# A change to a kernel

A Trainium2 kernel in raw Bass. Each change is traced through the code before it is run; then its result is given, and at the end why.

## The inputs

From the reference program:

~~~python
kernel_name = 'mk_prb_d1_jaxref_r8_1df775'
_drawn_inputs = setup_inputs
def setup_inputs(seed: int=0):
    np.random.seed(seed)
    _w = jnp.asarray
    def _L0_attn_setup():
        import jax, jax.numpy as jnp
        import numpy as np
        B, T, D, H = (4, 256, 128, 16)
        HD = D // H
        EPS = 1e-05
        NEG = 10000000000.0
        key = jax.random.key(seed)
        k1, k2, k3 = jax.random.split(key, 3)
        return {'target': jax.random.normal(k1, (B, T, D), dtype=jnp.float32), 'w_qkv': jax.random.normal(k2, (D, 3 * D), dtype=jnp.float32) * 0.02, 'w_proj': jax.random.normal(k3, (D, D), dtype=jnp.float32) * (0.02 / np.sqrt(24.0)), 'b_proj': jnp.zeros((D,), dtype=jnp.float32), 'ln_gamma': jnp.ones((D,), dtype=jnp.float32), 'ln_beta': jnp.zeros((D,), dtype=jnp.float32)}
    _L0_attn_in = _L0_attn_setup()
    def _L0_ffn_setup():
        import jax, jax.numpy as jnp
        import numpy as np
        E, D, MULT, K = (8, 128, 4, 2)
        B, S = (4, 256)
        H = MULT * D
        key = jax.random.key(seed)
        k0, k1, k2, k3 = jax.random.split(key, 4)
        x = jax.random.normal(k0, (B, S, D), dtype=jnp.float32)
        Wr = jax.random.normal(k1, (E, D), dtype=jnp.float32) * D ** (-0.5)
        W1 = jax.random.normal(k2, (E, D, H), dtype=jnp.float32) * D ** (-0.5)
        b1 = jnp.zeros((E, H), dtype=jnp.float32)
        W2 = jax.random.normal(k3, (E, H, D), dtype=jnp.float32) * H ** (-0.5)
        b2 = jnp.zeros((E, D), dtype=jnp.float32)
        return {'x': x, 'Wr': Wr, 'W1': W1, 'b1': b1, 'W2': W2, 'b2': b2}
    _L0_ffn_in = _L0_ffn_setup()
    _d = {'L0_attn_target': _L0_attn_in['target'], 'L0_attn_w_qkv': _L0_attn_in['w_qkv'], 'L0_attn_w_proj': _L0_attn_in['w_proj'], 'L0_attn_b_proj': _L0_attn_in['b_proj'], 'L0_attn_ln_gamma': _L0_attn_in['ln_gamma'], 'L0_attn_ln_beta': _L0_attn_in['ln_beta'], 'L0_ffn_Wr': _L0_ffn_in['Wr'], 'L0_ffn_W1': _L0_ffn_in['W1'], 'L0_ffn_b1': _L0_ffn_in['b1'], 'L0_ffn_W2': _L0_ffn_in['W2'], 'L0_ffn_b2': _L0_ffn_in['b2']}
    _x0 = _d['L0_attn_target']
    _d['L0_attn_target'] = jax.random.normal(jax.random.fold_in(jax.random.key(seed), 1), (32, 256, 128), dtype=_x0.dtype)
    del _x0
    return _d
def setup_inputs(seed=0):
    import zlib
    import numpy as np
    out = dict(_drawn_inputs(seed))
    spreads = {'L0_attn_b_proj': (0.0, 0.1),
     'L0_attn_ln_gamma': (1.0, 0.2),
     'L0_attn_ln_beta': (0.0, 0.1),
     'L0_ffn_b1': (0.0, 0.544),
     'L0_ffn_b2': (0.0, 0.371)}
    factors = {'L0_attn_w_qkv': 8.0, 'L0_attn_w_proj': 8.0}
    for name, (base, spread) in spreads.items():
        noise = np.random.default_rng([zlib.crc32(name.encode()), seed]).standard_normal(out[name].shape)
        drawn = base * np.exp(spread * noise) if base else spread * noise
        out[name] = jnp.asarray(drawn.astype(out[name].dtype))
    for name, factor in factors.items():
        out[name] = (out[name] * factor).astype(out[name].dtype)
    return out
~~~

## The kernel

This version passes the check below. Parts that the changes do not touch are left out, as marked.

~~~python
from contextlib import ExitStack
import concourse.bass as bass
from concourse import mybir
F32 = mybir.dt.float32
F16 = mybir.dt.float16
BF16 = mybir.dt.bfloat16
I32 = mybir.dt.int32
U32 = mybir.dt.uint32
ALU = mybir.AluOpType
ACT = mybir.ActivationFunctionType
AX = mybir.AxisListType
P = 128
def attention_and_moe(nc, x, w_qkv, w_proj, b_proj, gamma, beta, w_router, w1, b1, w2, b2, out):
    B, T, D = x.shape
    E, _, HID = w1.shape
    H = 16
    HD = D // H
    QT = T // P
    NT = B * QT
    HC = HID // P
    G, J = 4, 4
# ... lines 22 to 27 left out
    S = 2 * P
    NS = B * T * 2 // S + E
    SW = D + 5
    NOWHERE = float(1 << 29)
    CHUNKS = 4
    TC = NT // CHUNKS
    assert D == P and QT == 2 and HD == 8 and G * J == H and ROWS == 4 * HD
    ctx = ExitStack()
    with ctx:
        def sb(name, shape, dt=F32):
            return ctx.enter_context(nc.sbuf_tensor(name, shape, dt))
        def sem(name):
            return ctx.enter_context(nc.semaphore(name))
# ... lines 41 to 44 left out
        xn_rows = sb("xn_rows", [P, NT, SW])
# ... lines 46 to 50 left out
        wqkv = sb("wqkv", [P, 3 * D])
        wp = sb("wp", [P, D])
        w16 = sb("w16", [P, 2, 3 * D], F16)
        wr = sb("wr", [E, D])
# ... lines 55 to 58 left out
        beta_bc = sb("beta_bc", [P, D])
# ... lines 60 to 62 left out
        mean = sb("mean", [P, NT])
# ... lines 64 to 72 left out
        q_diag = sb("q_diag", [P, 2, G, J, T], F16)
        v_aug = sb("v_aug", [P, 2, QT, H, 32])
        shift = sb("shift", [P, QT, J, G])
        shift_T = sb("shift_T", [H, T], F16)
        probs = sb("probs", [P, 6, 2 * 512])
# ... lines 78 to 83 left out
        st2 = sb("st2", [P, QT, 6])
        mv2 = sb("mv2", [P, QT, 2])
        rstd2 = sb("rstd2", [P, QT])
# ... lines 87 to 93 stand in the diff
        red = sb("red", [P, NT])
        best = sb("best", [P, 2, NT], BF16)
        order = sb("order", [P, E])
        order16 = sb("order16", [P, E], BF16)
        after16 = sb("after16", [P, P], BF16)
        ones16 = sb("ones16", [P, P], BF16)
        one_rows = sb("one_rows", [P, P], F16)
        ones = sb("ones", [P, NT])
        padded = sb("padded", [P, E])
# ... lines 103 to 108 left out
        FIELDS = UNROLL + 2
# ... lines 110 to 136 left out
        LC = NT // LAST_CHUNKS
        parts = xn_rows[:, :, :].rearrange("p t d -> p (t d)")[:, 0:NT * D].rearrange("p (b t d) -> p b t d", b=PART_BUFS, d=2 * D)
        wide = [ctx.enter_context(nc.psum_tensor(f"wide{i}", [P, 1024], F32)) for i in range(2)]
# ... lines 140 to 145 stand in the diff
        var_ready = sem("var_ready")
        rstd_ready = sem("rstd_ready")
        moments_ready = sem("moments_ready")
# ... lines 149 to 159 left out
        filled = {n: sem(f"filled_{n}") for n in ("wide0", "wide1", "maxA", "maxB", "head", "misc")}
        emptied = {n: sem(f"emptied_{n}") for n in filled}
        piece_loaded = [sem(f"piece_loaded{u}") for u in range(2)]
        piece_high = sem("piece_high")
# ... lines 164 to 176 left out
        offset_ready = sem("offset_ready")
# ... lines 178 to 182 left out
        exp_router = sem("exp_router")
        route = sem("route")
# ... lines 185 to 201 left out
        placed = [sem(f"placed{u}") for u in range(DEST_BUFS)]
        parts_loaded = [sem(f"parts_loaded{u}") for u in range(PART_BUFS)]
        parts_added = sem("parts_added")
# ... lines 205 to 211 stand in the diff
            ("head", "o1", FINISH), ("maxA", "m2", MAXIMA), ("maxB", "m3", MAXIMA),
            ("misc", "v", MAXIMA), ("maxA", "m4", MAXIMA), ("wide0", "s0", SOFT),
            ("maxB", "m5", MAXIMA), ("wide1", "s1", SOFT), ("misc", "oT0", FINISH),
# ... lines 215 to 222 stand in the diff
        assert (TAIL - STAGES + 1) % 2 == 0
        SCORES = [(0, (0,)), (0, (1,)), (1, (0, 1)), (0, (2,)), (0, (3,)), (1, (2, 3))]
        def has(s, stage):
            return 0 <= s - stage < B if isinstance(s, int) else True
# ... lines 227 to 253 left out
        def steps(eng, step, after=((), ()), first_tile=None, written_out=False):
# ... lines 255 to 274 left out
        def tiles(eng, step, load=True, experts=None, begun=0):
# ... lines 276 to 286 left out
        def hides(s):
            return 1 <= s <= NS if isinstance(s, int) else True
        def pieces(s):
            if not isinstance(s, int):
                return ()
            return [i for i in range(PIECES) if s == TAIL + i + (i == PIECES - 1)]
        def sends(s, what):
            if s < TAIL:
# ... lines 295 to 301 stand in the diff
            w, at = 2 * (2 * i // PIECES) + low, 2 * HID * (i % (PIECES // 2))
            return w_parts[:, w, at:at + 2 * HID]
# ... lines 304 to 317 stand in the diff
            return bank[TRANSPOSED[g % 3]]
        def part_of_group(g, w):
            return xnT16[:, 2 * g:2 * g + 2, w, :]
        def wait_normed(eng, g):
            if g < ACT_GROUPS:
                eng.wait_ge(normed_act, g + 1)
            else:
                eng.wait_ge(normed_dve, g - ACT_GROUPS + 1)
        block = ctx.enter_context(nc.Block())
        @block.sync
        def _(sp):
            xt = x.rearrange("b (t p) d -> p (b t) d", p=P)
            for c in range(2 * CHUNKS):
                cols = slice(c * TC // 2, (c + 1) * TC // 2)
                sp.dma_start(x_all[:, cols, :], xt[:, cols, :]).then_inc(x_loaded[c], 16)
# ... lines 333 to 354 left out
            def step(s, par):
                for i in pieces(s):
                    if i >= 2:
                        sp.wait_ge(piece_low, i - 1)
                        load_piece(i)
                if has(s, MAXIMA):
                    b = s - MAXIMA
                    if has(s - 1, SOFT):
                        name, before = use(s - 1, "s5")
                        sp.wait_ge(filled[name], before + 1)
                    sp.wait_ge(rows_stored, b * 16 + 16)
                    sp.nop(nofuse=True)
                    load_half(b, 1 - par, 1)
                if isinstance(s, int) and s == MAXIMA:
                    fill_slots()
                if has(s, PROJECT):
                    made(sp, s, "qk")
                    sp.nop(nofuse=True)
                    sp.wait_ge(qk_high_ready, s + 1)
                    sp.nop(nofuse=True)
                    sp.dma_start(qk_rows[par, :, :, :, :].rearrange("c p t q -> p c (t q)"),
                                 split[:, :, :].rearrange("p (c t) q -> p c (t q)", c=2)).then_inc(rows_stored, 16)
                    if has(s, SOFT):
                        name, before = use(s, "s2")
                        sp.wait_ge(filled[name], before + 1)
                    sp.wait_ge(rows_stored, s * 16 + 16)
                    sp.nop(nofuse=True)
                    load_half(s, par, 0)
                if has(s, MAXIMA):
                    b = s - MAXIMA
                    made(sp, s, "shift")
                    sp.nop(nofuse=True)
# ... lines 387 to 395 stand in the diff
            sp.wait_ge(packing, EXPERTS_PACKED)
            def tile(s, k, experts):
# ... lines 398 to 400 left out
                later(sp, xg_used, s * 2 - 6, beyond(s, 3))
                sp.nop(nofuse=True)
                sp.dma_start(xg[:, quad, :, :], x_slots[bass.ds(s * S, S), :].rearrange("(t p) d -> p t d", p=P)).then_inc(xg_loaded[quad], 16)
            tiles(sp, tile, load=False)
            for u in range(DEST_BUFS):
                sp.wait_ge(placed[u], 32 * (NS // DEST_BUFS))
            both = parts_dram[0:2 * B * T, :].rearrange("(t p c) d -> p t (c d)", p=P, c=2)
            for c in range(LAST_CHUNKS):
                if c >= PART_BUFS:
                    sp.wait_ge(out_ready, c - PART_BUFS + 1)
                sp.dma_start(parts[:, c % PART_BUFS, :, :], both[:, LC * c:LC * (c + 1), :]).then_inc(parts_loaded[c % PART_BUFS], 16)
        @block.gpsimd
        def _(pool):
# ... lines 414 to 430 left out
            pool.affine_select(out=ident16[:, :], in_=ident16[:, :], compare_op=ALU.not_equal, fill=MASKED, base=0,
                               pattern=[[-1, P]], channel_multiplier=1).then_inc(consts, 1)
            pool.affine_select(out=mask16[:, :], in_=mask16[:, :], compare_op=ALU.is_ge, fill=-MASKED, base=0,
                               pattern=[[-1, P]], channel_multiplier=1).then_inc(consts, 1)
            pool.affine_select(out=after16[:, :], in_=after16[:, :], compare_op=ALU.is_gt, fill=-1.0, base=0,
                               pattern=[[1, P]], channel_multiplier=-1).then_inc(consts, 1)
            pool.iota(order[:, :], pattern=[[-1, E]], base=E, channel_multiplier=0,
                      allow_small_or_imprecise_dtypes=True).then_inc(consts, 1)
            pool.iota(tile_start[:, :], pattern=[[S, NS]], base=0, channel_multiplier=0,
                      allow_small_or_imprecise_dtypes=True).then_inc(consts, 1)
            pool.iota(xn_rows[:, :, D + 1], pattern=[[2 * P, NT]], base=0, channel_multiplier=2,
                      allow_small_or_imprecise_dtypes=True).then_inc(consts, 1)
            pool.memset(xn_rows[:, :, D + 3], 1.0).then_inc(consts, 1)
            pool.iota(minus_row[:, :], pattern=[[0, 1]], base=0, channel_multiplier=-1,
                      allow_small_or_imprecise_dtypes=True).then_inc(consts, 1)
            pool.iota(spare_row[:, :], pattern=[[P, NS * 2]], base=2 * B * T, channel_multiplier=1,
                      allow_small_or_imprecise_dtypes=True).then_inc(consts, 1)
# ... lines 448 to 470 stand in the diff
                                            in_=xn_rows[:, t, :], in_offset=None).then_inc(sent[t % 2], 16)
            def mask(s, u):
# ... lines 473 to 475 left out
                part = probs[:, u, :].rearrange("p (j q) -> p j q", q=width)[:, :, 0:P]
                pool.affine_select(out=part, in_=part, compare_op=ALU.is_ge, fill=0.0, base=0,
                                   pattern=[[0, n], [1, P]], channel_multiplier=-1).then_inc(probs_ready, 1)
            def sums(s):
                b = s - FINISH
                if has(s - 1, FINISH):
                    made(pool, s - 1, "proj")
                pool.tensor_tensor(xpb[:, :, :], xn_all[:, bass.ds(b * QT, QT), :],
                                   bproj_bc[:, :].rearrange("p (o d) -> p o d", o=1).to_broadcast([P, QT, D]), ALU.add).then_inc(xpb_ready, 1)
# ... lines 485 to 491 stand in the diff
                    for t in sends(s, what):
# ... lines 493 to 498 stand in the diff
                    pool.tensor_tensor(rstd2[:, :], mv2[:, :, 1], half[:, 0:QT], ALU.pow).then_inc(rstd2_ready, 1)
            steps(pool, step, written_out=True)
            def tile(s, k, experts):
                if second(s):
# ... lines 503 to 505 left out
                    for t in range(2):
                        pool.indirect_dma_start(out=parts_dram, out_offset=bass.IndirectOffsetOnAxis(ap=dest[:, of, t:t + 1].bitcast(U32), axis=0),
                                                in_=y[:, of % Y_BUFS, t, :], in_offset=None).then_inc(placed[of], 16)
# ... lines 509 to 521 stand in the diff
            def high_group(g):
                act.wait_ge(xnT_filled, g + 1)
                act.activation(part_of_group(g, 0), transposed(g)[:, :].rearrange("p (b q) -> p b q", b=2), ACT.Copy).then_inc(x_high, 1)
            def exp_of_logits():
                act.wait_ge(less_top, 2)
                act.activation(prob[:, :, :], prob[:, :, :], ACT.Exp, scale=1.0 / ROUTER_SCALE).then_inc(exp_router, 1)
                act.activation(top[:, 1, :], top[:, 1, :], ACT.Exp, scale=1.0 / ROUTER_SCALE).then_inc(exp_router, 1)
            def copy(s, what, dst, cols, rows=P, scale=1.0):
                ps, empty = full(act, s, what)
                act.activation(dst, ps[0:rows, 0:cols], ACT.Copy, scale=scale).then_inc(empty, 1)
# ... lines 532 to 537 stand in the diff
                        pass
                    elif what == "qk":
                        ps, _ = full(act, s, what)
                        later(act, rows_stored, s * 16, beyond(s, 0))
                        act.activation(split[:, 0:5:4, :], ps[:, :].rearrange("p (c q) -> p c q", c=2), ACT.Copy).then_inc(qk_hi_ready, 1)
                    elif what == "v":
# ... lines 544 to 549 stand in the diff
                        act.activation(o_T[:, 2 * half_:2 * half_ + 2, :], ps[:, :], ACT.Copy).then_inc(empty, 1)
                    elif what == "onT":
                        copy(s, what, o_nT[:, :], T)
                    elif what == "shift":
# ... lines 554 to 562 stand in the diff
                    act.activation(hT[:, par, c, :], wide[par][:, S * c:S * (c + 1)], ACT.Gelu,
                                   bias=b1_all[:, bass.ds(e, 1), c:c + 1].rearrange("p a b -> p (a b)")).then_inc(h_ready, 1)
            def high_hidden(s, par, half_):
                cs = slice(HC // 2 * half_, HC // 2 * (half_ + 1))
                act.wait_ge(h_ready, s * HC + HC // 2 * (half_ + 1))
                act.activation(hT_parts[:, par, 0, cs, :], hT[:, par, cs, :], ACT.Copy).then_inc(h_high, 1)
            def tile(s, k, experts):
# ... lines 570 to 573 left out
                if first(s):
                    act.wait_ge(xg_T_filled, s + 1)
                    act.activation(xgT[:, par, 0, :], bank[("maxA", "misc")[par]][:, 0:S], ACT.Copy).then_inc(xg_T_high, 1)
# ... lines 577 to 614 left out
        def _(dve):
# ... lines 616 to 624 left out
            def low_group(g):
                dve.wait_ge(x_high, g + 1)
                V.tensor_tensor(part_of_group(g, 1), transposed(g)[:, :].rearrange("p (b q) -> p b q", b=2), part_of_group(g, 0),
                                ALU.subtract).then_inc(x_low, 1)
            def low_router():
                dve.wait_ge(wr_high, 1)
                V.scalar_tensor_tensor(out=wr16[:, 1, :], in0=bank["head"][:, 0:E], scalar=ROUTER_SCALE, in1=wr16[:, 0, :],
                                       op0=ALU.mult, op1=ALU.subtract).then_inc(wr_low, 1)
            def tiles_moments(begin, end):
                for t in range(begin, end):
                    if t % 8 == 0:
                        dve.wait_ge(x_loaded[t // 8], 16)
                    V.bn_stats(stats[:, t, :], x_all[:, t, :]).then_inc(prep, 1)
            prep_count = 2
            def moments(c):
                nonlocal prep_count
                begin, end = MOMENTS[c]
                cols = slice(begin, end)
                prep_count += end - begin
                dve.wait_ge(prep, prep_count)
                me, mo, se, so = (stats[:, cols, k] for k in (1, 4, 2, 5))
                V.tensor_tensor(dev[:, cols], me, mo, ALU.subtract).then_inc(prep, 1)
                V.tensor_tensor(var[:, cols], se, so, ALU.add).then_inc(prep, 1)
                V.tensor_tensor(mean[:, cols], me, mo, ALU.add).then_inc(prep, 1)
                dve.wait_ge(prep, prep_count + 1)
                V.tensor_tensor(dev[:, cols], dev[:, cols], dev[:, cols], ALU.mult).then_inc(prep, 1)
                dve.wait_ge(prep, prep_count + 4)
                V.scalar_tensor_tensor(out=var[:, cols], in0=dev[:, cols], scalar=D / 4.0, in1=var[:, cols],
                                       op0=ALU.mult, op1=ALU.add).then_inc(prep, 1)
                dve.wait_ge(prep, prep_count + 5)
                V.scalar_tensor_tensor(out=var[:, cols], in0=var[:, cols], scalar=1.0 / D, in1=eps[:, 0:end - begin],
                                       op0=ALU.mult, op1=ALU.add).then_inc(var_ready, 1)
                prep_count += 5
            def offsets(c):
                cols = slice(*MOMENTS[c])
                dve.wait_ge(rstd_ready, c + 1)
                V.scalar_tensor_tensor(out=offset[:, cols], in0=mean[:, cols], scalar=-0.5, in1=rstd[:, cols],
                                       op0=ALU.mult, op1=ALU.mult).then_inc(moments_ready, 1)
            route_count = 0
            def then(ins):
                nonlocal route_count
                route_count += 1
                ins.then_inc(route, 1)
                dve.wait_ge(route, route_count)
# ... lines 669 to 672 left out
            def picks():
# ... lines 674 to 676 left out
                for c in range(2):
# ... lines 678 to 683 left out
                    if c == 0:
                        then(V.scalar_tensor_tensor(out=others[:, :, :].rearrange("p t e -> p (t e)"),
                                                    in0=pick16[:, 0, :, :].rearrange("p t e -> p (t e)"), scalar=-FAR,
                                                    in1=wide[0][:, 0:NT * E], op0=ALU.mult, op1=ALU.add))
                assert route_count == ROUTE_PICKED + 1, route_count
            def places():
# ... lines 690 to 724 stand in the diff
                packing_count += 1
                ins.then_inc(packing, 1)
                dve.wait_ge(packing, packing_count)
            def pack_experts():
                dve.wait_ge(slots_filled, 256)
                then_pack(V.tensor_tensor(past[:, :, :], tile_start[:, :].rearrange("p (t o) -> p t o", o=1).to_broadcast([P, NS, E]),
# ... lines 731 to 733 left out
                for j in range(FIELDS):
                    u, place = divmod(j, FIELDS // 2)
# ... lines 736 to 768 left out
            def add_and_measure(s):
# ... lines 770 to 772 left out
                V.tensor_tensor(x2[:, :, :], ps[:, 0:QT * D].rearrange("p (t d) -> p t d", t=QT), xpb[:, :, :], ALU.add).then_inc(empty, 1)
# ... lines 774 to 781 left out
                V.tensor_scalar(mv2[:, :, 1], mv2[:, :, 1], LN_EPS, None, ALU.add).then_inc(mv2_ready, 1)
            def last(s):
                b = s - LAST
                for t in range(QT):
# ... lines 786 to 791 stand in the diff
                    V.scalar_tensor_tensor(out=mine, in0=y2[:, t, :], scalar=rstd2[:, t:t + 1], in1=mine,
                                           op0=ALU.mult, op1=ALU.add).then_inc(res_ready, 1)
            def step(s, par):
                for _, what, stage_ in USES:
                    if not has(s, stage_):
                        pass
                    elif what[0] == "m":
                        maximum(s, int(what[1:]))
                    elif what == "qk":
                        low_parts(s)
                    elif what[:2] == "oT":
                        normalise(s, int(what[2:]))
                        if what == "oT1" and isinstance(s, int) and s == B + 1:
                            split_b2()
                    elif what == "proj":
                        for i in pieces(s - 1) if isinstance(s, int) else ():
                            low_piece(i)
# ... lines 809 to 814 stand in the diff
                dve.wait_ge(piece_high, i + 1)
                V.tensor_tensor(part_of(i, 1), piece[i % 2], part_of(i, 0), ALU.subtract).then_inc(piece_low, 1)
            def split_b2():
# ... lines 818 to 822 left out
                V.scalar_tensor_tensor(out=b2_parts[0:2, :, :], in0=b2_high[0:2, :, :], scalar=minus_row[:, :], in1=b2_twice[:, :, :],
                                       op0=ALU.mult, op1=ALU.add).then_inc(b2_ready, 1)
            def low_hidden(s, par, half_):
# ... lines 826 to 832 left out
                V.tensor_tensor(hT_parts[:, par, 1, cs, :], hT[:, par, cs, :], hT_parts[:, par, 0, cs, :],
                                ALU.subtract).then_inc(h_parts_ready, 1)
            def tile(s, k, experts):
                quad = k % 4
                par = quad % 2
                if first(s):
                    dve.wait_ge(xg_loaded[quad], (s - quad) * 4 + 16)
                    V.scalar_tensor_tensor(out=chosen[:, k, :, :], in0=xg[:, quad, :, D + 4:D + 5].to_broadcast([P, 2, 2]),
                                           scalar=padded_experts[:, bass.ds(s + 2, 1)], in1=xg[:, quad, :, D + 2:D + 4],
                                           op0=ALU.not_equal, op1=ALU.mult).then_inc(choosing, 1)
                    dve.wait_ge(choosing, s + 1)
                    V.tensor_tensor(chosen[:, k, :, :], chosen[:, k, :, :], xg[:, quad, :, D:D + 2], ALU.add).then_inc(xg_used, 1)
                    dve.wait_ge(xg_T_high, s + 1)
                    V.tensor_tensor(xgT[:, par, 1, :], bank[("maxA", "misc")[par]][:, 0:S], xgT[:, par, 0, :], ALU.subtract).then_inc(xg_T_ready, 1)
                    later(dve, placed[k], (s - k) * 4, beyond(s, DEST_BUFS - 1))
                    dve.wait_ge(xg_used, s * 2 + 1)
                    V.tensor_tensor(dest[:, k, :], chosen[:, k, :, 1], spare_row[:, bass.ds(s * 2, 2)], ALU.min).then_inc(xg_used, 1)
# ... lines 850 to 892 stand in the diff
                mine = parts[:, c % PART_BUFS, :, :]
                here = x_all[:, LC * c:LC * (c + 1), :]
                dve.wait_ge(parts_loaded[c % PART_BUFS], 16 * (c // PART_BUFS + 1))
                V.tensor_tensor(mine[:, :, 0:D], mine[:, :, 0:D], mine[:, :, D:2 * D], ALU.add).then_inc(parts_added, 1)
                dve.wait_ge(parts_added, c + 1)
                V.tensor_tensor(here, here, mine[:, :, 0:D], ALU.add).then_inc(out_ready, 1)
# ... lines 899 to 905 stand in the diff
            def router(g):
                pe.wait_ge(x_low, g + 1)
                for t in range(4 * g, 4 * g + 4):
                    for n_, (xp, wp_) in enumerate(PRODUCTS):
                        last = M(logits[:, t, :], xnT16[:, t // 2, xp, P * (t % 2):P * (t % 2 + 1)], wr16[:, wp_, :],
                                 start=(n_ == 0), stop=(n_ == 2), skip_group_check=True)
                if g == GROUPS - 1:
# ... lines 913 to 921 stand in the diff
                b = s - SOFT
                def scores(u):
# ... lines 924 to 926 left out
                    if kt == 0:
                        for h2 in range(2):
                            last = M(ps[:, 512 * h2:512 * (h2 + 1)], keys[:, gs[0], :],
                                     q_diag[:, par, gs[0], 2 * h2:2 * h2 + 2, :], start=True, stop=True)
                    else:
                        for n_, g in enumerate(gs):
                            last = M(ps[:, 512 * n_:512 * (n_ + 1)], keys[:, g, :],
                                     q_diag[:, par, g, :, P:T], start=True, stop=True)
                    last.then_inc(fill_, 1)
# ... lines 936 to 946 left out
                def values(half_, of, count):
# ... lines 948 to 950 left out
                    for n_ in range(2):
                        g = 2 * half_ + n_
                        for kt in range(QT):
                            for j in range(J):
# ... lines 955 to 959 left out
                                last = M(dst, v_aug[:, of, kt, J * g + j, :], p_, start=(kt == 0), stop=(kt == 1),
                                         skip_group_check=True)
                    last.then_inc(fill_, 1)
                def project_qk():
                    ps, fill_ = room(pe, s, "qk")
                    for c in range(2):
                        for n_, (wp_, xp) in enumerate(PRODUCTS):
                            last = M(ps[:, T * c:T * (c + 1)], w16[:, wp_, D * c:D * (c + 1)],
                                     xnT16[:, bass.ds(s, 1), xp, :].rearrange("p a q -> p (a q)"), start=(n_ == 0), stop=(n_ == 2))
                    last.then_inc(fill_, 1)
                def project_v():
                    ps, fill_ = room(pe, s, "v")
                    for t in range(QT):
                        for n_, (xp, wp_) in enumerate(PRODUCTS):
                            last = M(ps[:, D * t:D * (t + 1)], xnT16[:, bass.ds(s - 1, 1), xp, P * t:P * (t + 1)].rearrange("p a q -> p (a q)"),
                                     w16[:, wp_, 2 * D:3 * D], start=(n_ == 0), stop=(n_ == 2))
                    last.then_inc(fill_, 1)
                def transpose_sums(t):
# ... lines 978 to 980 left out
                    for g in range(G):
                        last = nc.tensor.transpose(ps[:, P * g:P * (g + 1)], o_T[:, g, P * t:P * (t + 1)], ident[:, :])
                    last.then_inc(fill_, 1)
                def transpose_shifts():
# ... lines 985 to 987 left out
                    for t in range(QT):
                        last = nc.tensor.transpose(ps[0:H, P * t:P * (t + 1)],
                                                   shift[:, t, :, :].rearrange("p j g -> p (j g)"), ident[:, :])
                    last.then_inc(fill_, 1)
                def transpose_normed():
                    made(pe, s, "oT1")
                    ps, fill_ = room(pe, s, "onT")
                    for t in range(QT):
                        last = nc.tensor.transpose(ps[:, P * t:P * (t + 1)], o_n[:, t, :, :].rearrange("p h d -> p (h d)"), ident[:, :])
                    last.then_inc(fill_, 1)
                def project_out():
                    made(pe, s, "onT")
                    ps, fill_ = room(pe, s, "proj")
                    for t in range(QT):
                        last = M(ps[:, D * t:D * (t + 1)], o_nT[:, P * t:P * (t + 1)], wp[:, :], start=True, stop=True)
# ... lines 1003 to 1029 left out
            def tile(s, k, experts):
# ... lines 1031 to 1033 left out
                if first(s):
                    pe.wait_ge(xg_loaded[quad], (s - quad) * 4 + 16)
                    later(pe, xg_T_ready, s - 1, beyond(s, 1))
                    for t in range(2):
                        last = nc.tensor.transpose(bank[("maxA", "misc")[par]][:, P * t:P * (t + 1)], xg[:, quad, t, 0:D], ident[:, :])
                    last.then_inc(xg_T_filled, 1)
                if second(s):
# ... lines 1041 to 1045 left out
                    for c in range(HC):
                        if c % 2 == 0:
                            pe.wait_ge(h_parts_ready, s * 2 + (c // 2 - 3))
                        for t in range(2):
                            for n_, (hp, wp_) in enumerate(PRODUCTS):
                                last = M(results[:, D * t:D * (t + 1)], hT_parts[:, par, hp, c, P * t:P * (t + 1)],
# ... lines 1052 to 1054 left out
                if first(s):
                    pe.wait_ge(xg_T_ready, s + 1)
                    for c in range(HC):
                        for n_, (wp_, xp) in enumerate(PRODUCTS):
                            last = M(wide[par][:, S * c:S * (c + 1)], w1_parts[:, wp_, bass.ds(e_1, 1), P * c:P * (c + 1)].rearrange("p a d -> p (a d)"),
# ... lines 1060 to 1070 left out
            for g in range(GROUPS):
# ... lines 1072 to 1076 left out
                for u in range(4):
                    last = nc.tensor.transpose(transposed(g)[:, P * u:P * (u + 1)], xn_all[:, 4 * g + u, :], ident[:, :])
                last.then_inc(xnT_filled, 1)
                if g > 0:
                    if g == 1:
                        pe.wait_ge(wr_low, 1)
                    router(g - 1)
                if g == EARLY_AFTER - 1:
# ... lines 1085 to 1090 stand in the diff
_INS = {
    "L0_attn_target": "x", "L0_attn_w_qkv": "w_qkv", "L0_attn_w_proj": "w_proj", "L0_attn_b_proj": "b_proj",
    "L0_attn_ln_gamma": "gamma", "L0_attn_ln_beta": "beta", "L0_ffn_Wr": "w_router",
# ... lines 1094 to 1109 left out
~~~

## The check

Each version is built for the chip and then run in the instruction-level simulator with its race detector on. The run must end, and the outputs must be finite and agree with the reference within bounds. A version can fail by a data race, a semaphore race, a deadlock, NaN or inf, wrong values, a read of memory that it has not written, or a refusal by the build. The simulator fills memory that was never written with NaN and refuses most reads of bytes that still belong to an earlier tile.

## Change 1, to the kernel above

~~~diff
--- before.py
+++ after.py
@@ -87,7 +87,10 @@
         y2 = sb("y2", [P, QT, D])
         PIECES = E
         piece = (pieces_f32[:, 0, :], pieces_f32[:, 1, :])
-        others, place, rank, prob = (probs[:, u, 0:NT * E].rearrange("p (t e) -> p t e", e=E) for u in range(4))
+        others, place, rank = (probs[:, u, 0:NT * E].rearrange("p (t e) -> p t e", e=E) for u in range(3))
+        place_by_expert = probs[:, 3, 0:NT * E].rearrange("p (e t) -> p e t", e=E)
+        prob = sb("prob", [P, NT, E])
+        goes_on = probs[:, 5, 512:1024].rearrange("p (e t) -> p e t", e=E)
         is_top16, key16 = (probs[:, 4, NT * E // 2 * u:NT * E // 2 * (u + 1)].bitcast(BF16).rearrange("p (t e) -> p t e", e=E) for u in range(2))
         pick16 = probs[:, 5, 0:NT * E].bitcast(BF16).rearrange("p (c t e) -> p c t e", c=2, e=E)
         top = sb("top", [P, 2, NT])
@@ -140,6 +143,8 @@
         logits = wide[0][:, 0:NT * E].rearrange("p (t e) -> p t e", e=E)
         bank = {n: ctx.enter_context(nc.psum_tensor(f"bank_{n}", [P, 512], F32)) for n in ("maxA", "maxB", "head", "misc")}
         x_loaded = [sem(f"x_loaded{c}") for c in range(2 * CHUNKS)]
+        router_loaded = sem("router_loaded")
+        qkv_loaded = sem("qkv_loaded")
         weights_loaded = sem("weights_loaded")
         consts = sem("consts")
         prep = sem("prep")
@@ -205,7 +210,7 @@
         out_ready = sem("out_ready")
         out_stored = sem("out_stored")
         PROJECT, MAXIMA, SOFT, FINISH, LAST = range(5)
-        SEND = SOFT
+        SEND = FINISH
         STAGES = 5
         USES = [
             ("maxA", "m0", MAXIMA), ("maxB", "m1", MAXIMA), ("misc", "qk", PROJECT),
@@ -215,8 +220,8 @@
             ("maxA", "m6", MAXIMA), ("maxB", "m7", MAXIMA), ("wide0", "s2", SOFT),
             ("misc", "oT1", FINISH), ("maxA", "m8", MAXIMA), ("maxB", "m9", MAXIMA),
             ("head", "onT", FINISH), ("wide1", "s3", SOFT), ("maxA", "m10", MAXIMA),
-            ("wide0", "s4", SOFT), ("maxB", "m11", MAXIMA), ("head", "o0", SOFT),
-            ("misc", "shift", MAXIMA), ("wide1", "s5", SOFT), ("head", "proj", FINISH),
+            ("wide0", "s4", SOFT), ("maxB", "m11", MAXIMA), ("wide1", "s5", SOFT),
+            ("head", "o0", SOFT), ("misc", "shift", MAXIMA), ("head", "proj", FINISH),
         ]
         LAST_AFTER, SUM_AFTER, SEND_AFTER = "shift", "s0", ("m0", "s2")
         TAIL = 24
@@ -295,7 +300,7 @@
                 places = SEND_AFTER
                 begin = 2 * (s - SEND)
             else:
-                places = ("m0", "s1", "s3") if (s - TAIL) % 2 == 0 else SEND_AFTER
+                places = ("m0", "m0", "s2") if (s - TAIL) % 2 == 0 else SEND_AFTER
                 begin = 2 * (TAIL - SEND) + (5 * (s - TAIL) + 1) // 2
             return [t for u, t in enumerate(range(begin, begin + len(places))) if places[u] == what and 0 <= t < NT]
         def part_of(i, low):
@@ -304,14 +309,15 @@
         def second(s):
             return s >= 2 if isinstance(s, int) else True
         GROUPS = NT // 4
-        ACT_GROUPS = 12
+        ACT_GROUPS = 13
         ROUTER_SCALE = 64.0
         BETA_PARTS = 8
         ROUTE_PICKED = 11
         EXPERTS_PACKED = 16
-        ROUTE_DONE = 38
-        MOMENTS = [(0, 8), (8, 16), (16, 32), (32, 48), (48, 64)]
-        assert NT == 64 and 4 * ACT_GROUPS == MOMENTS[-1][0]
+        ROUTE_DONE = 27
+        ROUTE_WEIGHTS = 31
+        MOMENTS = [(0, 8), (8, 16), (16, 24), (24, 40), (40, 56), (56, 64)]
+        assert NT == 64
         EARLY_AFTER = 4
         TRANSPOSED = ("maxA", "maxB", "head")
         def transposed(g):
@@ -387,9 +393,9 @@
                     for j in range(J):
                         row = ROWS * j + SHIFT_ROW
                         sp.dma_start(q_diag[row:row + 1, 1 - par, :, j, :], shift_T[G * j:G * (j + 1), :]).then_inc(shift_loaded, 16)
-            sp.wait_ge(consts, 25)
+            sp.wait_ge(consts, 26)
             step(0, 0)
-            sp.wait_ge(consts, 28)
+            sp.wait_ge(consts, 29)
             steps(sp, step)
             for u in range(2):
                 sp.wait_ge(sent[u], 32 * (NT // 2))
@@ -448,23 +454,34 @@
             pool.memset(fill[:, :, :], 0.0).then_inc(consts, 1)
             pool.wait_ge(consts, 24)
             pool.memset(fill[:, :, D + 1], NOWHERE).then_inc(fill_ready, 1)
-            pool.memset(q_diag[:, 0, :, :, :], 0.0).then_inc(consts, 1)
             for c, (begin, end) in enumerate(MOMENTS):
+                if c < 2:
+                    pool.memset(q_diag[:, 0, 2 * c:2 * c + 2, :, :], 0.0).then_inc(consts, 1)
                 pool.wait_ge(var_ready, c + 1)
                 pool.tensor_tensor(rstd[:, begin:end], var[:, begin:end], half[:, 0:end - begin], ALU.pow).then_inc(rstd_ready, 1)
                 if c == 1:
                     pool.wait_ge(w_high, 1)
                     pool.tensor_tensor(w16[:, 1, :], wqkv[:, :], w16[:, 0, :], ALU.subtract).then_inc(w_low, 1)
+                elif c == 2:
                     pool.memset(q_diag[:, 1, :, :, :], 0.0).then_inc(consts, 1)
-                elif c == 2:
+                elif c == 3:
                     pool.memset(v_aug[:, :, :, :, :], 0.0).then_inc(consts, 1)
-                    pool.wait_ge(consts, 27)
+                    pool.wait_ge(consts, 28)
                     pool.memset(v_aug[:, :, :, :, HD:HD + 1], 1.0).then_inc(consts, 1)
-            for c in range(BETA_PARTS):
+            pool.memset(goes_on[:, :, :], 1.0).then_inc(consts, 1)
+            pool.wait_ge(consts, 30)
+            pool.memset(goes_on[:, :, 0], 0.0).then_inc(consts, 1)
+            def add_beta(c):
                 tiles_ = slice(NT // BETA_PARTS * c, NT // BETA_PARTS * (c + 1))
-                wait_normed(pool, 2 * c + 1)
                 pool.tensor_tensor(x_all[:, tiles_, :], x_all[:, tiles_, :],
-                                   beta_bc[:, :].rearrange("p (o d) -> p o d", o=1).to_broadcast([P, NT // BETA_PARTS, D]), ALU.add).then_inc(offset_ready, 1)
+                                   beta_bc[:, :].rearrange("p (o d) -> p o d", o=1).to_broadcast([P, NT // BETA_PARTS, D]),
+                                   ALU.add).then_inc(offset_ready, 1)
+            wait_normed(pool, ACT_GROUPS - 1)
+            wait_normed(pool, GROUPS - 1)
+            pool.wait_ge(weights_loaded, 64)
+            pool.wait_ge(route, ROUTE_PICKED + 1)
+            for c in range(BETA_PARTS // 2):
+                add_beta(c)
             def send_tile(t):
                 for c in range(2):
                     pool.indirect_dma_start(out=x_slots, out_offset=bass.IndirectOffsetOnAxis(ap=slot_i[:, t, c:c + 1], axis=0),
@@ -485,7 +502,7 @@
             def step(s, par):
                 if isinstance(s, int) and s == SEND:
                     pool.wait_ge(slots_filled, 256)
-                    pool.wait_ge(route, ROUTE_DONE)
+                    pool.wait_ge(route, ROUTE_WEIGHTS)
                 for _, what, stage_ in USES:
                     if what[0] == "s" and what != "shift" and has(s, SOFT):
                         mask(s, int(what[1:]))
@@ -493,6 +510,9 @@
                         send_tile(t)
                     if what == SUM_AFTER and has(s, FINISH):
                         sums(s)
+                if s in (2, 3):
+                    for c in range(2 * s, 2 * s + 2):
+                        add_beta(c)
                 if has(s, FINISH):
                     b = s - FINISH
                     pool.wait_ge(mv2_ready, b * 3 + 3)
@@ -509,13 +529,13 @@
             tiles(pool, tile, load=False)
         @block.scalar
         def _(act):
-            act.dma_start(wqkv[:, :], w_qkv).then_inc(weights_loaded, 16)
+            act.dma_start(wr[:, :], w_router).then_inc(router_loaded, 16)
+            act.dma_start(wqkv[:, :], w_qkv).then_inc(qkv_loaded, 16)
             act.dma_start(wp[:, :], w_proj).then_inc(weights_loaded, 16)
-            act.dma_start(wr[:, :], w_router).then_inc(weights_loaded, 16)
             act.dma_start(bproj_bc[:, :], b_proj.rearrange("(o d) -> o d", o=1).to_broadcast([P, D])).then_inc(weights_loaded, 16)
             act.dma_start(gamma_bc[:, :], gamma.rearrange("(o d) -> o d", o=1).to_broadcast([P, D])).then_inc(weights_loaded, 16)
             act.dma_start(beta_bc[:, :], beta.rearrange("(o d) -> o d", o=1).to_broadcast([P, D])).then_inc(weights_loaded, 16)
-            act.wait_ge(weights_loaded, 96)
+            act.wait_ge(qkv_loaded, 16)
             act.activation(w16[:, 0, :], wqkv[:, :], ACT.Copy).then_inc(w_high, 1)
             act.wait_ge(wrT_filled, 1)
             act.activation(wr16[:, 0, :], bank["head"][:, 0:E], ACT.Copy, scale=ROUTER_SCALE).then_inc(wr_high, 1)
@@ -532,6 +552,9 @@
             def exp(s, u):
                 ps, empty = full(act, s, f"s{u}")
                 act.activation(probs[:, u, :], ps[:, :], ACT.Exp, scale=SCALE).then_inc(empty, 1)
+            def high_piece(i):
+                act.wait_ge(piece_loaded[i % 2], 16 * (i // 2 + 1))
+                act.activation(part_of(i, 0), piece[i % 2], ACT.Copy).then_inc(piece_high, 1)
             def step(s, par):
                 for _, what, stage_ in USES:
                     if not has(s, stage_):
@@ -544,6 +567,8 @@
                         ps, empty = full(act, s, what)
                         act.activation(v_aug[:, 1 - par, :, :, 0:HD],
                                        ps[:, 0:QT * D].rearrange("p (t h d) -> p t h d", t=QT, h=H), ACT.Copy).then_inc(empty, 1)
+                        for i in pieces(s):
+                            high_piece(i)
                     elif what in ("o0", "o1"):
                         ps, empty = full(act, s, what)
                         half_ = int(what[1:])
@@ -554,9 +579,6 @@
                         copy(s, what, shift_T[:, :], T, rows=H, scale=1.0 / SHIFT_UNIT)
                     elif what[0] == "s":
                         exp(s, int(what[1:]))
-                for i in pieces(s):
-                    act.wait_ge(piece_loaded[i % 2], 16 * (i // 2 + 1))
-                    act.activation(part_of(i, 0), piece[i % 2], ACT.Copy).then_inc(piece_high, 1)
             def hidden(s, par, e, half_):
                 act.wait_ge(h_filled, s * 2 + (half_ + 1))
                 for c in range(HC // 2 * half_, HC // 2 * (half_ + 1)):
@@ -690,35 +712,42 @@
                 nonlocal route_count
                 V.tensor_tensor(prob[:, :, :], logits[:, :, :], over_experts(top[:, 0, :]), ALU.subtract).then_inc(less_top, 1)
                 V.tensor_tensor(top[:, 1, :], top[:, 1, :], top[:, 0, :], ALU.subtract).then_inc(less_top, 1)
-                then(V.tensor_scalar(xn_rows[:, :, D + 4], best[:, 0, :], -1.0, float(E), ALU.mult, ALU.add))
                 dve.wait_ge(route_counts, 1)
                 total = wide[1][:, 512:1024]
-                then(V.tensor_reduce(padded[:, :], total.rearrange("p (t e) -> p e t", e=E), axis=AX.X, op=ALU.add))
+                then(V.tensor_reduce(padded[:, :], total.rearrange("p (e t) -> p e t", e=E), axis=AX.X, op=ALU.add))
                 then(V.tensor_scalar(padded_i[:, :], padded[:, :], float(S - 1), None, ALU.add))
                 then(V.tensor_scalar(padded_i[:, :], padded_i[:, :], S.bit_length() - 1, None, ALU.logical_shift_right))
                 then(V.tensor_scalar(padded[:, :], padded_i[:, :], float(S), None, ALU.mult))
                 then(V.tensor_tensor_scan(ends[:, :], ones[:, 0:E], padded[:, :], 0.0, ALU.mult, ALU.add))
                 then(V.tensor_tensor(padded[:, :], ends[:, :], padded[:, :], ALU.subtract))
-                for e in range(E):
-                    V.tensor_tensor_scan(place[:, :, e], ones[:, :], total.rearrange("p (t e) -> p t e", e=E)[:, :, e],
-                                         padded[:, e:e + 1], ALU.mult, ALU.add).then_inc(route, 1)
-                    route_count += 1
-                dve.wait_ge(exp_router, 2)
-                then(V.tensor_reduce(red[:, :], prob[:, :, :], axis=AX.X, op=ALU.add))
-                then(V.tensor_tensor(rank[:, :, :], wide[1][:, 0:512].rearrange("p (t e) -> p t e", e=E), place[:, :, :], ALU.add))
+                first_tile_total = total.rearrange("p (e t) -> p e t", e=E)[:, :, 0]
+                then(V.tensor_tensor(first_tile_total, first_tile_total, padded[:, :], ALU.add))
+                dve.wait_ge(consts, 31)
+                then(V.tensor_tensor_scan(place_by_expert[:, :, :].rearrange("p e t -> p (e t)"), goes_on[:, :, :].rearrange("p e t -> p (e t)"), total, 0.0,
+                                          ALU.mult, ALU.add))
+                then(V.tensor_tensor(rank[:, :, :], wide[1][:, 0:512].rearrange("p (t e) -> p t e", e=E),
+                                     place_by_expert[:, :, :].rearrange("p e t -> p t e"), ALU.add))
                 for c in range(2):
                     V.tensor_tensor((others, place)[c][:, :, :], pick16[:, c, :, :], rank[:, :, :], ALU.mult).then_inc(route, 1)
                     route_count += 1
-                then(V.reciprocal(xn_rows[:, :, D], red[:, :]))
-                then(V.tensor_tensor(red[:, :], top[:, 1, :], xn_rows[:, :, D], ALU.mult))
-                then(V.tensor_tensor(xn_rows[:, :, D + 2], red[:, :], xn_rows[:, :, D], ALU.subtract))
                 for c in range(2):
+                    dve.wait_ge(route, route_count - 1)
                     V.tensor_reduce(slot[:, c, :], (others, place)[c][:, :, :], axis=AX.X, op=ALU.add).then_inc(route, 1)
                     route_count += 1
                 for c in range(2):
                     dve.wait_ge(route, route_count - 1)
                     then(V.tensor_copy(slot_i[:, :, c], slot[:, c, :]))
                 assert route_count == ROUTE_DONE, route_count
+            def weights():
+                nonlocal route_count
+                dve.wait_ge(exp_router, 2)
+                then(V.tensor_reduce(red[:, :], prob[:, :, :], axis=AX.X, op=ALU.add))
+                V.tensor_scalar(xn_rows[:, :, D + 4], best[:, 0, :], -1.0, float(E), ALU.mult, ALU.add).then_inc(route, 1)
+                route_count += 1
+                then(V.reciprocal(xn_rows[:, :, D], red[:, :]))
+                then(V.scalar_tensor_tensor(out=xn_rows[:, :, D + 2], in0=top[:, 1, :], scalar=-1.0, in1=xn_rows[:, :, D],
+                                            op0=ALU.add, op1=ALU.mult))
+                assert route_count == ROUTE_WEIGHTS, route_count
             packing_count = 0
             def then_pack(ins):
                 nonlocal packing_count
@@ -786,6 +815,8 @@
                     V.scalar_tensor_tensor(out=y2[:, t, :], in0=x2[:, t, :], scalar=mv2[:, t, 0:1], in1=gamma_bc[:, :],
                                            op0=ALU.subtract, op1=ALU.mult).then_inc(y2_ready, 1)
                 dve.wait_ge(rstd2_ready, b * 1 + 1)
+                if isinstance(s, int) and s == LAST:
+                    dve.wait_ge(offset_ready, BETA_PARTS)
                 for t in range(QT):
                     dve.wait_ge(y2_ready, b * 2 + (t + 1))
                     mine = x_all[:, bass.ds(b * QT + t, 1), :].rearrange("p a d -> p (a d)")
@@ -809,6 +840,8 @@
                         add_and_measure(s)
                     if what == LAST_AFTER and has(s, LAST):
                         last(s)
+                if isinstance(s, int) and s == SOFT:
+                    weights()
                 if isinstance(s, int) and s == FINISH:
                     pack_experts()
             def low_piece(i):
@@ -850,43 +883,51 @@
                 if hides(s):
                     low_hidden(s - 1, 1 - par, 0)
                     low_hidden(s - 1, 1 - par, 1)
+            def half_of_mean(c):
+                nonlocal prep_count
+                V.tensor_scalar(mean[:, 4 * c:], mean[:, 4 * c:], 0.5, None, ALU.mult).then_inc(prep, 1)
+                prep_count += 1
+                dve.wait_ge(prep, prep_count)
             tiles_moments(0, 8)
             moments(0)
             tiles_moments(8, 12)
-            low_router()
             offsets(0)
             tiles_moments(12, 16)
             moments(1)
-            tiles_moments(16, 24)
+            tiles_moments(16, 20)
             offsets(1)
-            tiles_moments(24, 32)
+            low_router()
+            tiles_moments(20, 24)
             moments(2)
+            tiles_moments(24, 28)
             low_group(0)
+            offsets(2)
+            tiles_moments(28, 32)
+            low_group(1)
             tiles_moments(32, 40)
-            offsets(2)
-            low_group(1)
-            tiles_moments(40, 48)
             moments(3)
             low_group(2)
-            tiles_moments(48, 56)
+            tiles_moments(40, 48)
             offsets(3)
             low_group(3)
-            step(0, 0)
-            tiles_moments(56, 64)
+            tiles_moments(48, 56)
             moments(4)
             low_group(4)
-            dve.wait_ge(rstd_ready, 5)
-            cols = slice(*MOMENTS[4])
-            V.tensor_scalar(mean[:, cols], mean[:, cols], 0.5, None, ALU.mult).then_inc(prep, 1)
-            prep_count += 1
-            dve.wait_ge(prep, prep_count)
+            low_group(5)
+            tiles_moments(56, 64)
+            offsets(4)
+            moments(5)
+            low_group(6)
+            step(0, 0)
+            low_group(7)
+            dve.wait_ge(rstd_ready, 6)
+            half_of_mean(ACT_GROUPS)
             for g in range(ACT_GROUPS, GROUPS):
                 normalise_group(g)
-                low_group(g - ACT_GROUPS + 5)
-            for g in range(GROUPS - ACT_GROUPS + 5, GROUPS):
+                low_group(g - ACT_GROUPS + 8)
+            for g in range(GROUPS - ACT_GROUPS + 8, GROUPS):
                 low_group(g)
             picks()
-            dve.wait_ge(offset_ready, BETA_PARTS)
             steps(dve, step, after=((), (places,)), first_tile=lambda: tile(0, 0, None))
             tiles(dve, tile, load=False, begun=1)
             for c in range(LAST_CHUNKS):
@@ -899,7 +940,7 @@
         @block.tensor
         def _(pe):
             M = nc.tensor.matmul
-            pe.wait_ge(weights_loaded, 96)
+            pe.wait_ge(router_loaded, 16)
             pe.wait_ge(consts, 23)
             nc.tensor.transpose(bank["head"][:, 0:E], wr[:, :], ident[0:E, 0:E]).then_inc(wrT_filled, 1)
             PRODUCTS = ((0, 0), (0, 1), (1, 0))
@@ -913,9 +954,9 @@
                     last.then_inc(logits_filled, 1)
             def count_picks():
                 pe.wait_ge(route, ROUTE_PICKED + 1)
-                for n_, counting in enumerate((after16, ones16)):
+                for n_, (counting, order_) in enumerate(((after16, "p t e -> p (t e)"), (ones16, "p t e -> p e t"))):
                     for c in range(2):
-                        last = M(wide[1][:, 512 * n_:512 * (n_ + 1)], counting[:, :], pick16[:, c, :, :].rearrange("p t e -> p (t e)"),
+                        last = M(wide[1][:, 512 * n_:512 * (n_ + 1)], counting[:, :], pick16[:, c, :, :].rearrange(order_),
                                  start=(c == 0), stop=(c == 1))
                 last.then_inc(route_counts, 1)
             def step(s, par):
@@ -1085,6 +1126,7 @@
                     pe.wait_ge(w_low, 1)
                     step(0, 0)
             router(GROUPS - 1)
+            pe.wait_ge(weights_loaded, 64)
             experts = steps(pe, step, after=((), (count_picks,)), first_tile=first_tile)
             all_emptied(filled)
             tiles(pe, tile, experts=experts, begun=1)
~~~

### Trace

**1. Hunks in order.**
- probs views: `prob` becomes its own [P,64,8] tile; `place_by_expert` takes probs slot 3; `goes_on` takes slot 5, 512:1024.
- Semaphores `router_loaded` and `qkv_loaded` are new.
- `SEND` goes from 2 to 3; `s5` moves ahead of `o0` and `shift`; the tail `places` change.
- `ACT_GROUPS` 13, `ROUTE_DONE` 27, `ROUTE_WEIGHTS` 31, six `MOMENTS`.
- SP waits on consts 26 and 29.
- Pool: split q_diag memset, `goes_on` memsets, `add_beta` half up front and half in steps 2 and 3, send wait on 31.
- ACT: DMA order and waits; `high_piece` moves behind `v`.
- DVE: one scan instead of eight, `weights()`, a new prologue order, the offset_ready wait moved into `last`.
- PE: router_loaded wait, reordered `ones16` count, weights_loaded 64.

**2. consts.** `fill` brings 24. The two q_diag halves give 25 and 26, q_diag[1] 27, v_aug 28 (then `wait_ge(consts, 28)`), its ones 29, `goes_on` 30 (then wait 30), its zeros 31. SP's 26 covers q_diag[0] before step 0, and 29 covers q_diag[1] and v_aug. DVE's 31 covers `goes_on`. Could ACT's `v` write overtake the v_aug memset, now at c==3? The `rstd_ready` increments for c=4 and 5 follow it on Pool, and `offsets(4)` waits for 5, which ACT's groups from tile 40 need. The move keeps a later link in the chain.

**3. Loads.** weights_loaded now counts wp, bproj, gamma, beta: 4·16 = 64. PE's transpose of `wr` waits on router_loaded 16. ACT's cast of `wqkv` waits on qkv_loaded, and Pool's subtract waits on w_high. `wp`: PE waits on 64 before its steps. `bproj_bc` and `beta_bc`: Pool waits on 64 first. `gamma_bc` is read by DVE in `last`, after a projection that PE issued behind 64 and DVE consumed in `add_and_measure`. Every load has a wait before its reader.

**4. Moments.** prep starts at 2. Chunk 0: 2+8 = 10, then five increments, 15. Chunk 1: tiles 8 to 16, 23, then 28. Chunk 2: 36, then 41. Chunk 3: tiles 24–28, 28–32, 32–40, 57, then 62. Chunk 4: 78, 83. Chunk 5: 91, 96. Each call has exactly its own tiles before it. `half_of_mean(13)` scales columns 52 to 63 once. Columns 52–55 were already read unscaled by `offsets(4)`, a read that the later `prep` waits in `moments(5)` cover, and no ACT group reaches past tile 51. rstd_ready 6 covers the normalisation of 52–63. The values hold.

**5. Prologue order.** Does DVE wait on a group that cannot be ready? low_group(0) comes with offsets 0 and 1 done, groups 0–3, as before. low_group(1) and (2) come with tiles to 24, groups 0–5; 3 to 5 with groups to 9; 6 with groups to 13. ACT's interleaving is left out. Any fixed lookahead of up to three groups, the most that the old order allowed for group 0, is still served. Step 0 now follows low_group(6); PE fills `misc` at g==3 and then uses only maxA, maxB, head. Remaining lows: 7 before the loop, 8, 9, 10 inside the loop, then 11 to 15. No cycle appears in the printed lines, and low_router still precedes low_group(0).

**6. Routing counts.** After picks, 12. padded reduce 13, add 14, shift 15, multiply 16, ends 17, subtract 18, first-tile add 19, scan 20, rank 21, products 22 and 23, reduces 24 and 25, copies 26 and 27: `ROUTE_DONE`. Reduce c=0 waits for 22, its own product; c=1 waits for 23. `weights`: 28, 29, 30, 31. Both assertions hold.

**7. Routing values.** `ones16` times "p e t" lays totals as (e t), so the reduce and scan views agree. The scan computes goes_on·state + total; at t=0 the state is dropped and total already holds the expert's base, so it restarts correctly for each expert. Rank reads place as "p t e". The weight becomes (top−1)·recip, equal to top·recip − recip. The moving operand is 3-D strided against a 2-D output, as in `scores` with `q_diag[:, par, g, :, P:T]`. The in-place add has one PSUM input and an fp32 PSUM output, which the Trainium skill's PSUM page allows VectorE. The arithmetic is unchanged.

**8. probs reuse.** pick16 holds slot 5 words 0–511, `goes_on` 512–1023: disjoint. Could exp of s5 in step 2 overwrite `goes_on` early? The scan is older in DVE's queue than the pick16 products and slot reduces, which already needed ordering against exp. The ordering line is left out, but it has to cover those later reads. `prob` is read until the end of step 2, and its own tile removes that overlap; `exp_router` 2 precedes its reduce.

**9. Beta.** Pool waits for normed_act 13 and normed_dve 3, so no normalisation still reads `x_all`. Parts 0–3 go first, 4–5 at s=2, 6–7 at s=3: eight. Pool is `written_out`, so `s in (2, 3)` sees integers. DVE's new wait needs integer s==4. The assertion on TAIL − STAGES + 1 = 20 suggests a runtime loop from 4, in which that line might never be emitted. Is `last(4)` then unordered? It still waits `rstd2_ready` ≥ 1, incremented by Pool's pow at the end of step 3, after all eight adds. The GPSIMD page says consecutive Pool instructions are no barrier between cores, but completion needs all eight cores, and each core finishes its earlier share first. So that semaphore covers the adds with or without the extra wait.

**10. Removed DVE wait.** The old offset_ready wait also implied Pool's constants were written. consts 31 inside `places` now implies them before `pack_experts` uses `tile_start`.

**11. Sends.** s=3..23 send tiles 0..41; s=24 sends 42–44, s=25 45–46, s=26 from 47, s=32 62 and 63. Each tile goes once, 32·32 per semaphore. Pool waits for 31 at s=3; DVE reaches 31 at the end of step 2, which needs nothing from Pool's step 3.

**12. Pieces and USES.** Pieces fall at s=24..30 and 32; `v` exists through s=32, so none is lost. Piece i≥2 loads after low_piece(i−2), made no later than step s−1. `s5` keeps its order in wide1, and o0 before proj stays in head. PE scores for s5 need only ACT's earlier exp, so ACT placing exp s5 before o0 forms no cycle.

**13. Weighing.** No fault was followed to a failure. The riskiest access is DVE's `x_all` update in `last` against Pool's late `add_beta`; `dve.wait_ge(rstd2_ready, b * 1 + 1)` closes it. Hidden waits on constants or moments remain the residue. The forecast is a pass.

Verdict before the run: it passes the check (chance of passing: 77 in 100).

### Result

The version passed the check. It also gave the right result on a Trainium2 chip.

## Why change 1 passed

A near version failed with a data race:

~~~text
RaceCondition: Single-core race (core 0)
READ(probs) without proper synchronization with prior op WRITE(probs) which is DVE instruction #177, but this READ is only synchronized with DVE instructions through #176.
Prior Instruction I-3719 : DVE TensorTensor wait:S[route]>=21 out=[dt.float32@probs_set:[[6144, 128], [1, 512]]] in=[dt.bfloat16@probs_set+10240:[[12288, 128], [1, 512]], dt.float32@probs_set+2048:[[6144, 128], [1, 512]]] op=AluOpType.mult  update:S[route]++1
Current Instruction I-3721 : DVE TensorReduce out=[dt.float32@slot_set:[[128, 128], [1, 64]]] in=[dt.float32@probs_set:[[6144, 128], [8, 64], [1, 8]]] op=AluOpType.add axis=AxisListType.X  update:S[route]++1
~~~

From that version to this one:

~~~diff
--- before.py
+++ after.py
@@ -732,4 +732,5 @@
                     route_count += 1
                 for c in range(2):
+                    dve.wait_ge(route, route_count - 1)
                     V.tensor_reduce(slot[:, c, :], (others, place)[c][:, :, :], axis=AX.X, op=ALU.add).then_inc(route, 1)
                     route_count += 1
~~~

The riskiest place is in `places`. The old text put `then(V.reciprocal(...))` and two more `then` calls between the two products and the two slot reduces. Each `then` waits for the full `route_count`, so both products had completed before a reduce. Moving the weights out removes those waits and puts the reduces directly behind the products.

The line that holds it is `dve.wait_ge(route, route_count - 1)`. After the products the count is 23, so reduce 0 waits for 22, which includes the product into `others`. Reduce 1 waits for 23, which includes the one into `place`.

The near version differs by that line alone. Its message names the pair: I-3719, the TensorTensor that waits for route 21 and writes probs at offset 0, and I-3721, the TensorReduce that reads those 512 values. The read was ordered only through DVE instruction #176, and the write is #177. Program order on one engine did not count. The deciding rule is in the message and on the VectorE page, which says that the DRAIN does not make a same-engine read-after-write safe. The chip run here was of the version with the wait; the near version on a chip: not run.

The trace in hindsight. The forecast was right. Step 6 decided it: it recounted `route` to 27 and 31 and found "Reduce c=0 waits for 22, its own product; c=1 waits for 23", the exact hazard of the near version. It did not mention that the old protection was the `then` chain around the reciprocal, and step 13 ranked the `x_all` update as riskier. No conclusion of a step is false, but one detail in step 5 is: after g==3 PE does not use only maxA, maxB and head, because `router` also writes `logits` in `wide[0]`. That does not touch `misc`, so the step's point stands. Steps 5, 8 and 9 leaned on left-out lines: ACT's group interleaving, the order of exp against `probs`, and how `steps` hands out integers. The pass settles these for the simulated run only, and the separate chip run gave the right result.

To carry over. When independent work with its own waits is moved out from between a VectorE write and a VectorE read of the same SBUF bytes, check that a semaphore wait of the right count still stands before the read.
